# A change to a kernel

A Trainium2 kernel in raw Bass. Each change is traced through the code before it is run; then its result is given, and at the end why.

## The inputs

The reference program's inputs, by name, type and shape:

~~~text
L0_attn_x: float32 [2, 2048, 256]
L0_attn_rms_w: float32 [256]
L0_attn_Wf_w: float32 [256, 256]
L0_attn_Wf_b: float32 [256]
L0_attn_Wzg_w: float32 [256, 256]
L0_attn_Wz_w: float32 [256, 256]
L0_attn_Wga_w: float32 [256, 256]
L0_attn_Wgb_w: float32 [256, 256]
L0_attn_Wout_w: float32 [256, 256]
L0_attn_Wout_b: float32 [256]
L0_ffn_Wr: float32 [256, 4]
L0_ffn_br: float32 [4]
L0_ffn_Wg: float32 [4, 256, 1024]
L0_ffn_Wu: float32 [4, 256, 1024]
L0_ffn_Wd: float32 [4, 1024, 256]
L1_attn_W_in: float32 [1024, 256]
L1_attn_conv_w: float32 [512, 4]
L1_attn_conv_b: float32 [512]
L1_attn_W_x: float32 [160, 512]
L1_attn_W_dt: float32 [512, 128]
L1_attn_b_dt: float32 [512]
L1_attn_A_log: float32 [512, 16]
L1_attn_D: float32 [512]
L1_attn_W_out: float32 [256, 512]
L1_attn_b_out: float32 [256]
L1_ffn_weight: float32 [256, 256]
L1_ffn_bias: float32 [256]
~~~

## The kernel

This version passes the check below. Parts that the changes do not touch are left out, as marked.

~~~python
from contextlib import ExitStack
import concourse.bass as bass
from concourse import mybir
P = 128
B, T, D = 2, 2048, 256
KB = D // P
TILES = B * T // P
TPC = 4
CH = TPC * P
CPB = T // CH
CHUNKS = B * CPB
TPB = T // P
S0 = 256
SB = S0 // P
NE, FF = 4, 1024
FB = FF // P
HALF = FF // 2
SLOTS = TILES + NE - 1
ROWS = SLOTS + 1
DI, DS, DR, KC = 512, 16, 128, 4
DB = DI // P
XR = DR + 2 * DS
EPS = 1e-5
# ... lines 24 to 28 left out
ALU = mybir.AluOpType
ACT = mybir.ActivationFunctionType
AX_X = mybir.AxisListType.X
PROJ_F, PROJ_ZG, PROJ_Z, PROJ_GA, PROJ_GB = range(5)
G_XNT, G_X, G_OUT, G_Z01, G_DT, G_BC, G_DELTA, G_Z23, G_GATE, GROUPS = 0, 2, 6, 8, 10, 11, 12, 16, 18, 20
STATE_BUFS = 4
LAG = 2
SPLIT = 32
DA_BUFS = 2
def build(nc, a, out):
    with ExitStack() as ctx:
        def sem(name):
            return ctx.enter_context(nc.semaphore(name))
        def sb(stack, name, shape, dt=F32):
            return stack.enter_context(nc.sbuf_tensor(name, shape, dt))
        sorted_x = nc.dram_tensor("sorted_x", (ROWS * P, D), F32).ap()
        sorted_y = nc.dram_tensor("sorted_y", (SLOTS * P, D), F32).ap()
        c_rows = nc.dram_tensor("c_rows", (CHUNKS, DS, CH), F32).ap()
        mixed = nc.dram_tensor("mixed", (P, TILES, D), F32).ap()
        ident = sb(ctx, "ident", [P, P])
        ones = sb(ctx, "ones", [P, P])
        w_in = sb(ctx, "w_in", [P, KB, 2 * DI])
        w_x = sb(ctx, "w_x", [P, DB, DR + SPLIT + DS])
        pick = sb(ctx, "pick", [2 * SPLIT, DS], F32R)
        w_dt = sb(ctx, "w_dt", [P, DI])
        w_out = sb(ctx, "w_out", [P, DB, D])
# ... lines 55 to 104 left out
        bw_a = sb(l0, "bw_a", [P, KB])
        pick_f = sb(l0, "pick_f", [2 * SPLIT, DS])
        l0.close()
        l1 = ExitStack()
        xpad = sb(l1, "xpad", [P, DB, KC - 1 + CH])
        halo = [sb(l1, f"halo{b}", [P, DB, KC - 1]) for b in range(B)]
        z_silu = sb(l1, "z_silu", [P, DB, CH])
        xc = [sb(l1, f"xc{b}", [P, DB, CH]) for b in range(B)]
        delta = [sb(l1, f"delta{b}", [P, DB, CH]) for b in range(B)]
        du = [sb(l1, f"du{b}", [P, DB, CH]) for b in range(B)]
        bc_rows = sb(l1, "bc_rows", [2 * DS, CH])
        b_split = [sb(l1, f"b_split{b}", [2 * SPLIT, CH], F32R) for b in range(B)]
        g_silu = sb(l1, "g_silu", [P, TPC, D])
        x1 = [sb(l1, f"x1_{b}", [P, TPC, D]) for b in range(B)]
        carry1 = [sb(l1, f"carry1_{b}", [P, DS, DB]) for b in range(B)]
        dbu = [sb(l1, f"dbu{i}", [P, DB, CH]) for i in range(2)]
        hst = [sb(l1, f"hst{i}", [P, DB, CH]) for i in range(STATE_BUFS)]
        c_bc = sb(l1, "c_bc", [P, STATE_BUFS, CH])
        soft = sb(l1, "soft", [P, DB, CH])
        y_fin = sb(l1, "y_fin", [P, DB, CH])
        yg = sb(l1, "yg", [P, TPC, D])
        x_ld = soft[:, 0:2, :].rearrange("p a c -> p (a c)").rearrange("p (t d) -> p t d", d=D)
        mix1 = soft[:, 2:4, :].rearrange("p a c -> p (a c)").rearrange("p (t d) -> p t d", d=D)
        xn2T = [sb(l1, f"xn2T{b}", [P, KB, CH]) for b in range(B)]
        dt_sb = sb(l1, "dt_sb", [P, CH])
        o_st = sb(l1, "o_st", [P, TPC, D])
        st1 = sb(l1, "st1", [P, TPC, 6])
        ln1 = sb(l1, "ln1", [P, 8, TPC])
        l1.close()
        bank = [ctx.enter_context(nc.psum_tensor(f"bank{i}", [P, 512], F32)) for i in range(8)]
        ld_x = [sem(f"ld_x{i}") for i in range(2)]
# ... lines 136 to 192 left out
        m_full = sem("m_full")
        m_free = sem("m_free")
        x1_kept = sem("x1_kept")
        tap_ready = sem("tap_ready")
# ... lines 197 to 199 left out
        a_pre = sem("a_pre")
        delta_ready = sem("delta_ready")
        du_ready = sem("du_ready")
        scan_set = sem("scan_set")
        b_spread = sem("b_spread")
        b_high = sem("b_high")
        pick_ready = sem("pick_ready")
        c_stored = sem("c_stored")
        c_loaded = [sem(f"c_loaded{i}") for i in range(2)]
        dA_ready = sem("dA_ready")
        dbu_ready = sem("dbu_ready")
        scan_done = sem("scan_done")
        carry_done = sem("carry_done")
        hc_ready = sem("hc_ready")
        y_added = sem("y_added")
        gates_ready = sem("gates_ready")
        skip_added = sem("skip_added")
        y_ready = sem("y_ready")
        out_mul = sem("out_mul")
        out_ready = sem("out_ready")
        stored = sem("stored")
        def group(turn, g):
            return GROUPS * (turn + 1) + g
        block = ctx.enter_context(nc.Block())
        def wait_past(eng, semaphore, value):
            if not isinstance(value, int) or value > 0:
                eng.wait_ge(semaphore, value)
        @block.sync
        def _(sp):
# ... lines 229 to 244 left out
            for t, name in ((w_in, "w_in"), (w_x, "w_x"), (w_dt, "w_dt"), (w_out, "w_out"), (bias1, "bias1"),
                            (cols1, "cols1"), (negA, "a_log"), (pick_f, "pick")):
                sp.dma_start(t[:], a[name]).then_inc(ld_w1, 16)
            with sp.Fori(0, CHUNKS) as c:
# ... lines 249 to 252 left out
            def load(j, u):
                sp.dma_start(xg[:, u, :], sorted_x[bass.ds(j * P, P), :]).then_inc(xg_loaded[u], 16)
            def store(j, u):
                sp.wait_ge(ye_ready, j + 1)
                sp.dma_start(sorted_y[bass.ds(j * P, P), :], ye[:, u, :]).then_inc(ye_stored[u], 16)
# ... lines 258 to 268 left out
            sp.wait_ge(ye_stored[1], 16 * (SLOTS // 2))
            sp.sem_inc(layer0_done, 1)
            sp.wait_ge(layer0_done, 5)
            def load_chunk(q, b, j):
                wait_past(sp, delta_ready, DB * q)
                sp.sem_inc(sp_passed, 1)
                sp.dma_start(x_ld, a["x"][:, bass.ds(b * TPB + j * TPC, TPC), :]).then_inc(x_in, 16)
                sp.dma_start(mix1, mixed[:, bass.ds(b * TPB + j * TPC, TPC), :]).then_inc(x_in, 16)
            def store_chunk(q, b, j):
                sp.wait_ge(out_ready, 2 * q + 2)
                sp.sem_inc(sp_passed, 1)
                sp.dma_start(out[:, bass.ds(b * TPB + j * TPC, TPC), :], o_st[:]).then_inc(stored, 16)
            def store_c(q):
                sp.wait_ge(m_free, group(q - 1, G_BC) + 1)
                sp.sem_inc(sp_passed, 1)
                sp.dma_start(c_rows[bass.ds(q, 1), :, :], bc_rows[DS:2 * DS, :]).then_inc(c_stored, 16)
            def load_c(q, m):
                if m == 0:
                    sp.wait_ge(c_stored, 16 * q + 16)
                    sp.sem_inc(sp_passed, 1)
                if m < 2:
                    wait_past(sp, hc_ready, DS * q + 2 * m - 2 if not isinstance(q, int) or q > 0 else 0)
                else:
                    sp.wait_ge(hc_ready, DS * q + 2 * m - 2)
                sp.sem_inc(sp_passed, 1)
                slot = 2 * m % STATE_BUFS
                src = c_rows[bass.ds(q, 1), 2 * m:2 * m + 2, :].broadcast_to([P, 2, CH])
                sp.dma_start(c_bc[:, slot:slot + 2, :], src).then_inc(c_loaded[m % 2], 16)
            def scan(q, b, j, ahead, before):
                for m in range(DS // 2):
                    load_c(q, m)
                    if m == 0 and ahead is not None:
                        load_chunk(q + 1, 1 - b, ahead)
                    if m == 5 and before:
                        store_chunk(q - 1, 1 - b, before[0])
                    if m == 6 and ahead is not None:
                        store_c(q + 1)
# ... lines 306 to 317 left out
        def _(pool):
# ... lines 319 to 326 left out
            with pool.Fori(0, CHUNKS) as c:
                pool.wait_ge(st_ready, c + 1)
                pool.sem_inc(pool_passed, 1)
                for i in range(TPC):
                    pool.indirect_dma_start(
# ... lines 332 to 336 left out
            def fetch_experts(q):
                pool.wait_ge(idx_ready, q + 1)
                wait_past(pool, x1_kept, q)
                pool.sem_inc(pool_passed, 1)
                for i in range(TPC):
                    pool.indirect_dma_start(
                        yg[:, i, :], None, sorted_y[:], bass.IndirectOffsetOnAxis(idx4[:, i:i + 1], 0),
                    ).then_inc(y_in, 16)
            def rstd(q):
                pool.wait_ge(var1_ready, q + 1)
                pool.tensor_tensor(ln1[:, 5, :], ln1[:, 4, :], neg_half[:, 0:TPC], ALU.pow).then_inc(rstd1_ready, 1)
            def make_delta(q, b, d):
                pool.wait_ge(soft_ready, 2 * q + 2)
                pool.tensor_tensor(delta[b][:, d, :], delta[b][:, d, :], soft[:, d, :],
                                   ALU.add).then_inc(delta_ready, 1)
            def make_du(q, b, d):
                pool.wait_ge(delta_ready, DB * q + d + 1)
                pool.tensor_tensor(du[b][:, d, :], delta[b][:, d, :], xc[b][:, d, :],
                                   ALU.mult).then_inc(du_ready, 1)
            def prepare(q, b, n):
                if n == 0:
# ... lines 358 to 369 left out
            def scan(q, b, ahead, fetch):
                for n in range(DS):
                    g = DS * q + n
                    pool.wait_ge(carry_done, g + 1)
                    pool.wait_ge(c_loaded[n // 2 % 2], 64 * q + 16 * (n // 4 + 1))
                    h = hst[n % STATE_BUFS]
                    c = c_bc[:, n % STATE_BUFS, :].unsqueeze(1).broadcast_to([P, DB, CH])
                    pool.tensor_tensor(h[:], h[:], c, ALU.mult).then_inc(hc_ready, 1)
                    if ahead:
                        prepare(q + 1, 1 - b, n)
                    if n == 14 and fetch:
                        fetch_experts(q + 2)
# ... lines 382 to 391 left out
        def _(act):
            act.wait_ge(ld_small, 16 * 6)
            def turn_normed(c):
                for k in range(KB):
                    act.wait_ge(xn_turned, KB * c + k + 1)
                    act.copy(xT[:, k, :], bank[k][:]).then_inc(xnT_ready, 1)
# ... lines 398 to 400 left out
            act.wait_ge(shifted, 1)
            act.activation(rt[:, 2], rt[:, 1], ACT.Exp).then_inc(exp_ready, 1)
            def mixer(c):
                for k in range(KB):
# ... lines 405 to 420 left out
            def turn_in(j):
                act.wait_ge(xg_turned, j + 1)
                act.copy(xgT, bank[0][:, 0:D]).then_inc(xgT_ready, 1)
            def gate(j, half):
                act.wait_ge(up_ready, 2 * j + half + 1)
                act.activation(silu_g[:, half, :], bank[1 + 2 * half][:], ACT.Silu).then_inc(silu_ready, 1)
            def turn_hidden(j, half):
                act.wait_ge(hid_turned, 2 * j + half + 1)
                act.copy(hidT[:, half * FB // 2:(half + 1) * FB // 2, :], bank[5 + half][:]).then_inc(hidT_ready, 1)
# ... lines 430 to 442 left out
            act.wait_ge(ld_w1, 16 * 8)
            act.activation(negA[:], negA[:], ACT.Exp).then_inc(a_pre, 1)
            act.wait_ge(a_pre, 1)
            act.mul(negA[:], negA[:], -1.0).then_inc(a_pre, 1)
            for k in range(KB):
                act.wait_ge(bw_turned, k + 1)
                act.copy(bwT[:, k, :], bank[6 + k][:, 0:D]).then_inc(bwT_ready, 1)
            act.wait_ge(a_pre, 2)
            act.wait_ge(bwT_ready, KB)
            act.sem_inc(layer0_done, 1)
            act.wait_ge(layer0_done, 5)
            M = bank[7]
            def take(turn, g):
                act.wait_ge(m_full, group(turn, g) + 1)
            def silus(q, b, j, prepares, gates):
                if prepares:
                    act.wait_ge(y_in, 64 * (q + 1) + 64)
                    for i in range(TPC):
                        act.activation(yg[:, i, :], yg[:, i, :], ACT.Silu,
                                       scale=top_w[:, bass.ds((1 - b) * TPB + j * TPC + i, 1)]).then_inc(y_silu, 1)
                if gates:
                    act.wait_ge(m_free, group(q - 1, G_GATE) + 2)
                    act.activation(z_silu[:], z_silu[:], ACT.Silu).then_inc(gates_ready, 1)
                    act.activation(g_silu[:], g_silu[:], ACT.Silu).then_inc(gates_ready, 1)
            def turn_xn2(t, b, k):
                take(t, G_XNT + k)
                act.copy(xn2T[b][:, k, :], M[:]).then_inc(m_free, 1)
            def x_half(t, d):
                take(t, G_X + d)
                act.wait_ge(v_pre, PRE_STEPS * (t + 1) + PRE_HALO)
                act.copy(xpad[:, d, KC - 1:], M[:]).then_inc(m_free, 1)
                act.wait_ge(m_free, group(t, G_X + d) + 1)
                act.activation(soft[:, d, :], xpad[:, d, 0:CH], ACT.Copy, scale=cols1[:, d, 0:1]).then_inc(tap_ready, 1)
            def raw_out(t, h):
                take(t, G_OUT + h)
                if h == 0:
                    wait_past(act, stored, 16 * (t - 1))
                act.copy(o_st[:, 2 * h:2 * h + 2, :], M[:]).then_inc(m_free, 1)
            def z_half(t, d):
                take(t, (G_Z01 if d < 2 else G_Z23 - 2) + d)
                if d == 0:
                    wait_past(act, y_ready, DB * t)
                act.copy(z_silu[:, d, :], M[:]).then_inc(m_free, 1)
            def gate_half(t, h):
                take(t, G_GATE + h)
                if h == 0:
                    wait_past(act, out_mul, 2 * t)
                act.copy(g_silu[:, 2 * h:2 * h + 2, :], M[:]).then_inc(m_free, 1)
            def silu_conv(q, b):
                for d in range(DB):
                    act.wait_ge(conv_ready, DB * q + d + 1)
                    act.activation(xc[b][:, d, :], soft[:, d, :], ACT.Silu,
                                   bias=cols1[:, d, KC:KC + 1]).then_inc(xc_ready, 1)
            def dt_rows(t):
                take(t, G_DT)
                act.copy(dt_sb[:], M[:]).then_inc(m_free, 1)
            def bc(t, b):
                take(t, G_BC)
                act.copy(bc_rows[:], M[0:2 * DS, :])
                act.copy(b_split[b][0:DS, :], M[0:DS, :])
                act.copy(b_split[b][SPLIT:SPLIT + DS, :], M[SPLIT:SPLIT + DS, :]).then_inc(b_high, 1)
            def softplus(t, b, d):
                take(t, G_DELTA + d)
                act.activation(soft[:, d, :], M[:], ACT.Abs, bias=cols1[:, d, KC + 1:KC + 2]).then_inc(a_pre, 1)
                act.activation(delta[b][:, d, :], M[:], ACT.Relu,
                               bias=cols1[:, d, KC + 1:KC + 2]).then_inc(m_free, 1)
            def log_part(q):
                act.wait_ge(a_pre, 2 + DB * (q + 1))
                act.activation(soft[:], soft[:], ACT.Exp, scale=-1.0).then_inc(soft_ready, 1)
                act.wait_ge(soft_ready, 2 * q + 1)
                act.activation(soft[:], soft[:], ACT.Ln, bias=ones[:, 0:1]).then_inc(soft_ready, 1)
            def slot(t, b, k, prepares, gates, before):
                if prepares:
                    if k in (6, 7):
                        turn_xn2(t, 1 - b, k - 6)
                    if 8 <= k < 8 + DB:
                        x_half(t, k - 8)
                    if k == 14:
                        silu_conv(t + 1, 1 - b)
                    if k == 16:
                        dt_rows(t)
                    if k == 17:
                        bc(t, 1 - b)
                    if 19 <= k < 19 + DB:
                        softplus(t, 1 - b, k - 19)
                    if k == 23:
                        log_part(t + 1)
                if before and k in (12, 13):
                    raw_out(t, k - 12)
                if gates:
                    if k in (14, 15):
                        z_half(t, k - 14)
                    if k in (23, 24):
                        z_half(t, k - 21)
                    if k in (25, 26):
                        gate_half(t, k - 25)
            def scan(q, b, j, before):
                ahead = j is not None
                for n in range(DS):
                    g = DS * q + n
                    for d in range(DB):
                        u = DB * g + d
                        if n == 0:
                            act.wait_ge(delta_ready, DB * q + d + 1)
                        act.wait_ge(scan_done, u + 1)
                        act.activation(bank[4 + u_bank(d)][:], delta[b][:, d, :], ACT.Exp,
                                       scale=negA[:, d, n:n + 1]).then_inc(dA_ready, 1)
                        if d == 1:
                            slot(q, b, 2 * n, ahead, True, before)
                    slot(q, b, 2 * n + 1, ahead, True, before)
                    if n == 0:
                        silus(q, b, j, ahead, before)
# ... lines 555 to 568 left out
        def _(v):
            steps = [0]
            def then(ins):
                steps[0] += 1
                ins.then_inc(v0, 1)
                v.wait_ge(v0, steps[0])
# ... lines 575 to 581 left out
            then(v.tensor_scalar(mean0[:], mean0[:], 0.5, None, ALU.mult))
            then(v.tensor_tensor(tmp0[:, 2, :], me, mo, ALU.subtract))
            then(v.scalar_tensor_tensor(tmp0[:, 2, :], tmp0[:, 2, :], 0.25, tmp0[:, 2, :], ALU.mult, ALU.mult))
            then(v.tensor_tensor(tmp0[:, 3, :], qe, qo, ALU.add))
# ... lines 586 to 594 left out
            def normed_tiles(c):
                wait_past(v, xn_turned, KB * c)
                for i in range(TPC):
                    t = c * TPC + i
                    v.tensor_scalar(xn_st[:, i, :], x_sb[:, bass.ds(t, 1), :], mean0[:, bass.ds(t, 1)],
                                    rstd0[:, bass.ds(t, 1)], ALU.subtract, ALU.mult).then_inc(xn_ready, 1)
            normed_tiles(0)
            with v.Fori(1, CHUNKS) as c:
                normed_tiles(c)
            def per_tile(x):
                return x.unsqueeze(2).broadcast_to([P, TILES, NE])
            def per_expert(x):
                return x.unsqueeze(1).broadcast_to([P, TILES, NE])
            br, prio = small[:, 0:NE], small[:, NE:2 * NE]
            steps128 = small[:, 2 * NE:2 * NE + TILES]
# ... lines 610 to 614 left out
            then(v.tensor_reduce(rs[:, 0, :], logits, AX_X, ALU.max))
            v.tensor_tensor(shift, logits, per_tile(rs[:, 0, :]), ALU.subtract).then_inc(shifted, 1)
            then(v.tensor_tensor(eq, logits, per_tile(rs[:, 0, :]), ALU.is_equal))
            then(v.tensor_tensor(eq, eq, per_expert(prio), ALU.mult))
# ... lines 619 to 630 left out
            cmp = rt[:, 7].rearrange("p t e -> p (t e)").rearrange("p (e t) -> p e t", e=NE)
            then(v.tensor_tensor(cmp, cnt.unsqueeze(2).broadcast_to([P, NE, TILES]),
                                 steps128.unsqueeze(1).broadcast_to([P, NE, TILES]), ALU.is_gt))
            nt, end, start = rs[:, 4, 0:NE], rs[:, 5, 0:NE], rs[:, 6, 0:NE]
            then(v.tensor_reduce(nt, cmp, AX_X, ALU.add))
            then(v.tensor_tensor_scan(end, rs[:, 3, 0:NE], nt, 0.0, ALU.mult, ALU.add))
            then(v.tensor_tensor(start, end, nt, ALU.subtract))
            then(v.tensor_tensor(cum, cum, tot, ALU.subtract))
            then(v.tensor_tensor(cum, cum, rank_ps, ALU.add))
            then(v.scalar_tensor_tensor(cum, per_expert(start), float(P), cum, ALU.mult, ALU.add))
# ... lines 641 to 644 left out
            ef = eidf[:, :, 0:NE - 1]
            then(v.tensor_tensor(ef, slot_no.unsqueeze(2).broadcast_to([1, n_slot, NE - 1]),
                                 start[0:1, 1:NE].unsqueeze(1).broadcast_to([1, n_slot, NE - 1]), ALU.is_ge))
            then(v.tensor_reduce(eidf[:, :, NE - 1], ef, AX_X, ALU.add))
            v.tensor_copy(eid[:], eidf[:, :, NE - 1]).then_inc(eid_ready, 1)
            v.wait_ge(ld_w0, 32)
            then(v.tensor_copy(wo_b[:, 0], wo_f[:]))
            then(v.tensor_tensor(wo_r, wo_f[:], wo_b[:, 0], ALU.subtract))
            then(v.tensor_copy(wo_b[:, 1], wo_r))
            then(v.tensor_tensor(wo_r, wo_r, wo_b[:, 1], ALU.subtract))
            then(v.tensor_copy(wo_b[:, 2], wo_r))
            def mixer(c, b):
                k = [0]
                def chain(ins):
                    k[0] += 1
                    ins.then_inc(v_l0, 1)
                    return c * L0_STEPS + k[0]
                wait_past(v, scattered, 64 * c)
                wait_past(v, mix_added, 2 * c)
                for i in range(TPC):
                    t = c * TPC + i
                    v.tensor_scalar(xn_st[:, i, :], x_sb[:, bass.ds(t, 1), :], mean0[:, bass.ds(t, 1)],
                                    rstd0[:, bass.ds(t, 1)], ALU.subtract, ALU.mult)
                    v.tensor_scalar(xr_st[:, i, :], x_sb[:, bass.ds(t, 1), :], mean0[:, bass.ds(t, 1)],
                                    rr0[:, bass.ds(t, 1)], ALU.subtract, ALU.mult)
                v.tensor_copy(idx4[:], dest_u[:, bass.ds(c * TPC, TPC)]).then_inc(st_ready, 1)
                for s in range(SB):
# ... lines 672 to 702 left out
            def hidden(j, half):
                v.wait_ge(silu_ready, 2 * j + half + 1)
                v.tensor_tensor(hid[:, half, :], silu_g[:, half, :], bank[2 + 2 * half][:],
                                ALU.mult).then_inc(hid_ready, 1)
            def result(j, u, waits):
                v.wait_ge(down_ready, j + 1)
                if waits is not None:
                    v.wait_ge(ye_stored[u], waits)
                v.tensor_copy(ye[:, u, :], bank[7][:, 0:D]).then_inc(ye_ready, 1)
# ... lines 712 to 731 left out
            for k in range(KB):
                then(v.scalar_tensor_tensor(bw_t[:, k, :], bw_t[:, k, :], bw_a[:, k:k + 1], bw_w[:, k, :],
                                            ALU.mult, ALU.subtract))
            v.tensor_tensor(bw_t[:], bw_t[:], bw_w, ALU.add).then_inc(bw_ready, 1)
            v.wait_ge(ld_w1, 16 * 8)
            v.tensor_copy(pick[:], pick_f[:]).then_inc(pick_ready, 1)
            v.wait_ge(pick_ready, 1)
            v.wait_ge(bw_ready, 1)
            v.sem_inc(layer0_done, 1)
            v.wait_ge(layer0_done, 5)
            M = bank[7]
            for b in range(B):
                v.memset(carry1[b][:], 0.0).then_inc(scan_set, 1)
                v.memset(halo[b][:], 0.0).then_inc(scan_set, 1)
                v.memset(b_split[b][:].bitcast(F32), 0.0).then_inc(scan_set, 1)
            v.wait_ge(scan_set, 6)
            def at(q, step):
                return PRE_STEPS * q + step
            def places(q, b, j):
                wait_past(v, y_in, 64 * q)
                v.tensor_copy(idx4[:], dest_u[:, bass.ds(b * TPB + j * TPC, TPC)]).then_inc(idx_ready, 1)
            def residual(q, b):
# ... lines 754 to 764 left out
                v.tensor_tensor(ln1[:, 0, :], me, mo, ALU.add)
                v.tensor_tensor(ln1[:, 1, :], me, mo, ALU.subtract)
                v.tensor_tensor(ln1[:, 2, :], qe, qo, ALU.add).then_inc(v_pre, 1)
                v.wait_ge(v_pre, at(q, 8))
# ... lines 769 to 773 left out
            def normed(q):
                v.wait_ge(rstd1_ready, q + 1)
                for i in range(TPC):
                    ins = v.tensor_scalar(x_ld[:, i, :], yg[:, i, :], ln1[:, 3, i:i + 1], ln1[:, 5, i:i + 1],
                                          ALU.subtract, ALU.mult)
                ins.then_inc(xn2_ready, 1)
            def conv(q, b, d):
                v.wait_ge(tap_ready, DB * q + d + 1)
                for k in range(1, KC):
                    v.wait_ge(v_pre, at(q, 9 + (KC - 2) * d + k - 1))
                    v.scalar_tensor_tensor(soft[:, d, :], xpad[:, d, k:k + CH], cols1[:, d, k:k + 1],
                                           soft[:, d, :], ALU.mult, ALU.add
                                           ).then_inc(v_pre if k < KC - 1 else conv_ready, 1)
            def low_part(q, b):
                v.wait_ge(b_high, q + 1)
                low = b_split[b][SPLIT:SPLIT + DS, :]
                v.tensor_tensor(low, M[SPLIT:SPLIT + DS, :], low.bitcast(F32), ALU.subtract).then_inc(m_free, 1)
            def keep_x1(q, b):
                wait_past(v, out_ready, 2 * (q - 1))
                v.tensor_copy(x1[b][:], yg[:]).then_inc(x1_kept, 1)
            def slot(q, b, k, ahead, before):
                if ahead:
                    if k == 2:
                        residual(q + 1, 1 - b)
                    if k == 4:
                        normed(q + 1)
                    if 11 <= k < 11 + DB:
                        conv(q + 1, 1 - b, k - 11)
                    if k == 15:
                        v.tensor_copy(halo[1 - b][:], xpad[:, :, CH:CH + KC - 1])
                    if k == 17:
                        low_part(q + 1, 1 - b)
                if before:
                    if k == 4:
                        finish(q - 1, 1 - b)
                    if k == 15:
                        result1(q - 1, 1 - b)
                if ahead and k == 16:
                    keep_x1(q + 1, 1 - b)
            def finish(q, b):
                v.wait_ge(y_added, DS * q + DS + STATE_BUFS)
                v.wait_ge(gates_ready, 2 * q + 2)
                wait_past(v, m_free, group(q, G_OUT) + 2 if not isinstance(q, int) or q > 0 else 0)
                for d in range(DB):
                    v.scalar_tensor_tensor(y_fin[:, d, :], xc[b][:, d, :], cols1[:, d, KC + 2:KC + 3], bank[d][:],
                                           ALU.mult, ALU.add).then_inc(skip_added, 1)
                for d in range(DB):
                    v.wait_ge(skip_added, DB * q + d + 1)
                    v.tensor_tensor(y_fin[:, d, :], y_fin[:, d, :], z_silu[:, d, :], ALU.mult).then_inc(y_ready, 1)
            def result1(q, b):
                for h in range(2):
                    two = slice(2 * h, 2 * h + 2)
                    v.wait_ge(m_free, group(q + 1, G_OUT + h) + 1)
                    v.tensor_tensor(o_st[:, two, :], o_st[:, two, :], g_silu[:, two, :], ALU.mult).then_inc(out_mul, 1)
                    v.wait_ge(out_mul, 2 * q + h + 1)
                    v.tensor_tensor(o_st[:, two, :], o_st[:, two, :], x1[b][:, two, :],
                                    ALU.add).then_inc(out_ready, 1)
            def scan(q, b, ahead, before, fetch_j):
                for n in range(DS):
                    g = DS * q + n
                    if n == 0:
                        v.wait_ge(du_ready, DB * q + DB)
                    v.wait_ge(b_spread, g + 1)
                    v.tensor_tensor(dbu[n % 2][:], du[b][:],
                                    bank[6][:].unsqueeze(1).broadcast_to([P, DB, CH]), ALU.mult
                                    ).then_inc(dbu_ready, 1)
                    slot(q, b, 2 * n, ahead, before)
                    v.wait_ge(dbu_ready, g + 1)
                    h = hst[n % STATE_BUFS]
                    v.wait_ge(y_added, g + 1)
                    for d in range(DB):
                        u = DB * g + d
                        v.wait_ge(dA_ready, u + 1)
                        v.tensor_tensor_scan(h[:, d, :], bank[4 + u_bank(d)][:], dbu[n % 2][:, d, :],
                                             carry1[b][:, n, d:d + 1], ALU.mult, ALU.add).then_inc(scan_done, 1)
                    v.wait_ge(scan_done, DA_BUFS + DB * g + DB)
                    v.tensor_copy(carry1[b][:, n, :], h[:, :, CH - 1]).then_inc(carry_done, 1)
                    slot(q, b, 2 * n + 1, ahead, before)
                    if n == 9 and fetch_j is not None:
                        places(q + 2, b, fetch_j)
            v.sem_inc(scan_done, DA_BUFS)
            places(0, 0, 0)
            for k in range(2 * DS):
# ... lines 857 to 868 left out
        def _(pe):
# ... lines 870 to 932 left out
            def turn_in(j, u, loads):
                pe.wait_ge(xg_loaded[u], 16 * loads)
                for k in range(KB):
                    ins = pe.transpose(bank[0][:, k * P:(k + 1) * P], xg[:, u, k * P:(k + 1) * P], ident[:])
                ins.then_inc(xg_turned, 1)
            def up(j, e, half):
                if half == 0:
                    pe.wait_ge(xgT_ready, j + 1)
                for n, w in enumerate((w_g, w_u)):
                    for k in range(KB):
                        ins = pe.matmul(bank[1 + 2 * half + n][:], xgT[:, k, :],
                                        w[:, bass.ds(e * (KB * FF) + (k * FF + half * HALF), HALF)],
                                        start=(k == 0), stop=(k == KB - 1))
                ins.then_inc(up_ready, 1)
            def turn_hidden(j, half):
                pe.wait_ge(hid_ready, 2 * j + half + 1)
                for i in range(FB // 2):
                    ins = pe.transpose(bank[5 + half][:, i * P:(i + 1) * P], hid[:, half, i * P:(i + 1) * P],
                                       ident[:])
                ins.then_inc(hid_turned, 1)
            def down(j, e):
                pe.wait_ge(hidT_ready, 2 * j + 2)
                wait_past(pe, ye_ready, j)
                for i in range(FB):
                    ins = pe.matmul(bank[7][:, 0:D], hidT[:, i, :], w_d[:, bass.ds(e * (FB * D) + i * D, D)],
                                    start=(i == 0), stop=(i == FB - 1))
                ins.then_inc(down_ready, 1)
            def expert(j):
                return pe.value_load(eid[0:1, bass.ds(j, 1)], min_val=0, max_val=NE - 1)
            turn_in(0, 0, 1)
            e0 = expert(0)
# ... lines 964 to 967 left out
            def pair(jj):
                for u in range(2):
                    j = 1 + 2 * jj + u
                    e = expert(j)
                    up(j, e, 0)
                    turn_hidden(j - 1, 1)
                    up(j, e, 1)
                    turn_in(j + 1, u, jj + 2)
                    down(j - 1, expert(j - 1))
                    turn_hidden(j, 0)
# ... lines 978 to 985 left out
                for o in range(KB):
                    ins = pe.transpose(bank[6 + k][:, o * P:(o + 1) * P], bw_t[:, o, k * P:(k + 1) * P], ident[:])
                ins.then_inc(bw_turned, 1)
            pe.wait_ge(bwT_ready, KB)
            pe.sem_inc(layer0_done, 1)
            pe.wait_ge(layer0_done, 5)
            M = bank[7]
            def claim(turn, g):
                wait_past(pe, m_free, group(turn, g))
            def skip(turn, g, n):
                wait_past(pe, m_free, group(turn, g))
                pe.sem_inc(m_full, n)
                pe.sem_inc(m_free, n)
            def turn_xn2(t, k):
                pe.wait_ge(xn2_ready, t + 2)
                claim(t, G_XNT + k)
                for i in range(TPC):
                    ins = pe.transpose(M[:, i * P:(i + 1) * P], x_ld[:, i, k * P:(k + 1) * P], ident[:])
                ins.then_inc(m_full, 1)
            def in_proj(t, b, e, g):
                claim(t, g)
                for k in range(KB):
                    ins = pe.matmul(M[:], w_in[:, k, e * P:(e + 1) * P], xn2T[b][:, k, :],
                                    start=(k == 0), stop=(k == KB - 1))
                ins.then_inc(m_full, 1)
            def x_half(t, b, d):
                if d == 0:
                    pe.wait_ge(m_free, group(t, G_XNT) + 2)
                in_proj(t, b, d, G_X + d)
            def z_half(t, b, d):
                in_proj(t, b, DB + d, (G_Z01 if d < 2 else G_Z23 - 2) + d)
            def gate_half(t, b, h):
                claim(t, G_GATE + h)
                for i in range(2):
                    o, r = M[:, i * D:(i + 1) * D], (2 * h + i) * P
                    pe.matmul(o, ones[0:1, :], bias1[:, 0, :], start=True, stop=False)
                    for k in range(KB):
                        ins = pe.matmul(o, xn2T[b][:, k, r:r + P], bwT[:, k, :], start=False, stop=(k == KB - 1))
                ins.then_inc(m_full, 1)
            def low_rank(t, b, g, lo, n):
                pe.wait_ge(xc_ready, DB * (t + 1) + DB)
                claim(t, g)
                for d in range(DB):
                    ins = pe.matmul(M[0:n, :], w_x[:, d, lo:lo + n], xc[b][:, d, :], start=(d == 0),
                                    stop=(d == DB - 1))
                ins.then_inc(m_full, 1)
            def dt(t, d):
                claim(t, G_DELTA + d)
                pe.matmul(M[:], w_dt[:, d * P:(d + 1) * P], dt_sb[:], start=True, stop=True).then_inc(m_full, 1)
            def out_proj(t, h):
                pe.wait_ge(y_ready, DB * t)
                claim(t, G_OUT + h)
                for i in range(2):
                    o, r = M[:, i * D:(i + 1) * D], (2 * h + i) * P
                    pe.matmul(o, ones[0:1, :], bias1[:, 1, :], start=True, stop=False)
                    for d in range(DB):
                        ins = pe.matmul(o, y_fin[:, d, r:r + P], w_out[:, d, :], start=False,
                                        stop=(d == DB - 1))
                ins.then_inc(m_full, 1)
            def slot(t, b, k, prepares, gates, before):
                if prepares:
                    if k in (5, 6):
                        turn_xn2(t, k - 5)
                    if 7 <= k < 7 + DB:
                        x_half(t, 1 - b, k - 7)
                    if k == 15:
                        low_rank(t, 1 - b, G_DT, 0, DR)
                    if k == 16:
                        low_rank(t, 1 - b, G_BC, DR, SPLIT + DS)
                    if 18 <= k < 18 + DB:
                        dt(t, k - 18)
                elif k in (5, 15):
                    skip(t, *((G_XNT, G_OUT - G_XNT) if k == 5 else (G_DT, G_Z23 - G_DT)))
                if before and k in (11, 12):
                    out_proj(t, k - 11)
                if not before and k == 11:
                    skip(t, G_OUT, 2)
                if gates:
                    if k in (13, 14):
                        z_half(t, b, k - 13)
                    if k in (22, 23):
                        z_half(t, b, k - 20)
                    if k in (24, 25):
                        gate_half(t, b, k - 24)
                elif k in (13, 22):
                    skip(t, *((G_Z01, 2) if k == 13 else (G_Z23, 4)))
            def spread(q, b, n):
                g = DS * q + n
                if n == 0:
                    pe.wait_ge(m_free, group(q - 1, G_BC) + 1)
                wait_past(pe, dbu_ready, g)
                pe.matmul(bank[6][:], pick[:, n:n + 1].broadcast_to([2 * SPLIT, P]), b_split[b][:],
                          start=True, stop=True).then_inc(b_spread, 1)
            def add_up(q, n, blocks):
                g = DS * q + n
                if blocks[0] == 0:
                    pe.wait_ge(hc_ready, g + 1)
                    if n == 0:
                        wait_past(pe, skip_added, DB * q)
                for d in blocks:
                    ins = pe.matmul(bank[d][:], ident[:], hst[n % STATE_BUFS][:, d, :], start=(n == 0),
                                    stop=(n == DS - 1))
                if blocks[-1] == DB - 1:
                    ins.then_inc(y_added, 1)
            def scan(q, b, ahead, before):
                for n in range(DS):
                    if n == 0:
                        spread(q, b, 0)
                    if n + 1 < DS:
                        spread(q, b, n + 1)
                    for half in range(2):
                        slot(q, b, 2 * n + half, ahead, True, before)
                        blocks = range(half * DB // 2, (half + 1) * DB // 2)
                        if n >= LAG:
                            add_up(q, n - LAG, blocks)
                        elif before:
                            add_up(q - 1, DS + n - LAG, blocks)
            pe.sem_inc(y_added, STATE_BUFS)
            for k in range(2 * DS):
                slot(-1, 1, k, True, False, False)
# ... lines 1106 to 1112 left out
            for n in range(DS - LAG, DS):
                add_up(CHUNKS - 1, n, range(DB))
            skip(CHUNKS, G_XNT, G_OUT - G_XNT)
            for h in range(2):
                out_proj(CHUNKS, h)
L0_SB = 5
L0_STEPS = SB * L0_SB
PRE_HALO = 1
PRE_STEPS = 9 + DB * (KC - 2)
def u_bank(d):
    return d % DA_BUFS
def kernel(L0_attn_x, L0_attn_rms_w, L0_attn_Wf_w, L0_attn_Wf_b, L0_attn_Wzg_w, L0_attn_Wz_w, L0_attn_Wga_w,
           L0_attn_Wgb_w, L0_attn_Wout_w, L0_attn_Wout_b, L0_ffn_Wr, L0_ffn_br, L0_ffn_Wg, L0_ffn_Wu, L0_ffn_Wd,
           L1_attn_W_in, L1_attn_conv_w, L1_attn_conv_b, L1_attn_W_x, L1_attn_W_dt, L1_attn_b_dt, L1_attn_A_log,
           L1_attn_D, L1_attn_W_out, L1_attn_b_out, L1_ffn_weight, L1_ffn_bias):
    import numpy as np
    import concourse.bacc as bacc
    from concourse.bass_utils import run_bass_kernel_spmd
    def rows(w):
        w = np.asarray(w)
        return np.swapaxes(w.reshape(w.shape[0] // P, P, *w.shape[1:]), 0, 1)
    def spread(r):
        r = np.asarray(r)
        return np.broadcast_to(r, (P, *r.shape))
    wt = [rows(np.asarray(w).T) for w in (L0_attn_Wf_w, L0_attn_Wzg_w, L0_attn_Wz_w, L0_attn_Wga_w, L0_attn_Wgb_w)]
    experts = [np.stack([rows(np.asarray(w)[e]) for e in range(NE)], 1).reshape(P, -1)
               for w in (L0_ffn_Wg, L0_ffn_Wu, L0_ffn_Wd)]
    consts = np.concatenate([np.arange(NE, 0, -1), P * np.arange(TILES), np.arange(SLOTS + 1)]).astype(np.float32)
    w_xT = np.asarray(L1_attn_W_x).T
    w_xT = np.concatenate([w_xT, w_xT[:, DR:DR + DS]], 1)
    arrays = {
        "x": rows(np.asarray(L0_attn_x).reshape(B * T, D)),
        "cols0": np.stack([rows(L0_attn_rms_w), rows(L0_attn_Wf_b)], 2),
        "w_r": rows(L0_ffn_Wr),
        "tri": np.triu(np.ones((P, P), np.float32), 1),
        "small": np.concatenate([spread(L0_ffn_br), spread(consts)], 1),
        "bias0": np.asarray(L0_attn_Wout_b).reshape(1, D),
        "ident": np.eye(P, dtype=np.float32),
        "w0": np.stack(wt, 1),
        "wo": rows(np.asarray(L0_attn_Wout_w).T),
        "w_g": experts[0], "w_u": experts[1], "w_d": experts[2],
        "w_in": rows(np.asarray(L1_attn_W_in).T),
        "w_x": rows(w_xT),
        "pick": np.kron(np.ones((2, 1)), np.eye(SPLIT, DS)).astype(np.float32),
        "w_dt": np.asarray(L1_attn_W_dt).T,
        "w_out": rows(np.asarray(L1_attn_W_out).T),
        "bias1": np.stack([np.asarray(L1_ffn_bias), np.asarray(L1_attn_b_out)])[None],
        "cols1": np.concatenate([rows(L1_attn_conv_w)] + [rows(c)[:, :, None] for c in
                                (L1_attn_conv_b, L1_attn_b_dt, L1_attn_D)], 2),
        "a_log": rows(L1_attn_A_log),
        "bw_w": rows(L1_ffn_weight),
    }
    nc = bacc.Bacc("TRN2", target_bir_lowering=False, num_devices=1)
    ins, aps = {}, {}
    for name, x in arrays.items():
        x = np.ascontiguousarray(x)
        ins[f"in_{name}"] = x
        aps[name] = nc.dram_tensor(f"in_{name}", x.shape, mybir.dt.from_np(x.dtype), kind="ExternalInput").ap()
    out = nc.dram_tensor("out_0", (P, TILES, D), F32, kind="ExternalOutput").ap()
    build(nc, aps, out)
    r = run_bass_kernel_spmd(nc, [ins], core_ids=[0])
    got = r.results[0]["out_0"]
    return np.ascontiguousarray(np.swapaxes(got, 0, 1)).reshape(B, T, D)
~~~

## The check

Each version is built for the chip and then run in the instruction-level simulator with its race detector on. The run must end, and the outputs must be finite and agree with the reference within bounds. A version can fail by a data race, a semaphore race, a deadlock, NaN or inf, wrong values, a read of memory that it has not written, or a refusal by the build. The simulator fills memory that was never written with NaN and refuses most reads of bytes that still belong to an earlier tile. The race detector takes semaphore waits and drains, with what follows from them, as order. Queue order serves between TensorE's matmuls and transposes, except in the row-tile case below; on another engine it does not order a compute instruction's write after an earlier compute instruction's read, whatever the distance. It also counts as data races, when nothing orders them, two engines on one PSUM bank and 32-partition quadrant, reads included; two matmuls from different row tiles of one tiling mode into one bank and quadrant; and two Pool instructions in which different Q7 cores both read or both write the same 16 partitions, the cores being counted from each operand's start partition. A wait on an engine's compute instruction covers its earlier compute instructions. Most reads of SBUF or PSUM bytes last written under another tensor's name are refused, padding included.

## Change 1, to the kernel above

~~~diff
--- before.py
+++ after.py
@@ -34,7 +34,7 @@
 STATE_BUFS = 4
 LAG = 2
 SPLIT = 32
-DA_BUFS = 2
+DA_BUFS = DB
 def build(nc, a, out):
     with ExitStack() as ctx:
         def sem(name):
@@ -123,6 +123,7 @@
         soft = sb(l1, "soft", [P, DB, CH])
         y_fin = sb(l1, "y_fin", [P, DB, CH])
         yg = sb(l1, "yg", [P, TPC, D])
+        dA = sb(l1, "dA", [P, DA_BUFS, CH])
         x_ld = soft[:, 0:2, :].rearrange("p a c -> p (a c)").rearrange("p (t d) -> p t d", d=D)
         mix1 = soft[:, 2:4, :].rearrange("p a c -> p (a c)").rearrange("p (t d) -> p t d", d=D)
         xn2T = [sb(l1, f"xn2T{b}", [P, KB, CH]) for b in range(B)]
@@ -218,6 +219,8 @@
         out_mul = sem("out_mul")
         out_ready = sem("out_ready")
         stored = sem("stored")
+        def shared(g):
+            return bank[6 + g % 2]
         def group(turn, g):
             return GROUPS * (turn + 1) + g
         block = ctx.enter_context(nc.Block())
@@ -451,9 +454,9 @@
             act.wait_ge(bwT_ready, KB)
             act.sem_inc(layer0_done, 1)
             act.wait_ge(layer0_done, 5)
-            M = bank[7]
             def take(turn, g):
                 act.wait_ge(m_full, group(turn, g) + 1)
+                return shared(g)
             def silus(q, b, j, prepares, gates):
                 if prepares:
                     act.wait_ge(y_in, 64 * (q + 1) + 64)
@@ -465,26 +468,26 @@
                     act.activation(z_silu[:], z_silu[:], ACT.Silu).then_inc(gates_ready, 1)
                     act.activation(g_silu[:], g_silu[:], ACT.Silu).then_inc(gates_ready, 1)
             def turn_xn2(t, b, k):
-                take(t, G_XNT + k)
+                M = take(t, G_XNT + k)
                 act.copy(xn2T[b][:, k, :], M[:]).then_inc(m_free, 1)
             def x_half(t, d):
-                take(t, G_X + d)
+                M = take(t, G_X + d)
                 act.wait_ge(v_pre, PRE_STEPS * (t + 1) + PRE_HALO)
                 act.copy(xpad[:, d, KC - 1:], M[:]).then_inc(m_free, 1)
                 act.wait_ge(m_free, group(t, G_X + d) + 1)
                 act.activation(soft[:, d, :], xpad[:, d, 0:CH], ACT.Copy, scale=cols1[:, d, 0:1]).then_inc(tap_ready, 1)
             def raw_out(t, h):
-                take(t, G_OUT + h)
+                M = take(t, G_OUT + h)
                 if h == 0:
                     wait_past(act, stored, 16 * (t - 1))
                 act.copy(o_st[:, 2 * h:2 * h + 2, :], M[:]).then_inc(m_free, 1)
             def z_half(t, d):
-                take(t, (G_Z01 if d < 2 else G_Z23 - 2) + d)
+                M = take(t, (G_Z01 if d < 2 else G_Z23 - 2) + d)
                 if d == 0:
                     wait_past(act, y_ready, DB * t)
                 act.copy(z_silu[:, d, :], M[:]).then_inc(m_free, 1)
             def gate_half(t, h):
-                take(t, G_GATE + h)
+                M = take(t, G_GATE + h)
                 if h == 0:
                     wait_past(act, out_mul, 2 * t)
                 act.copy(g_silu[:, 2 * h:2 * h + 2, :], M[:]).then_inc(m_free, 1)
@@ -494,15 +497,17 @@
                     act.activation(xc[b][:, d, :], soft[:, d, :], ACT.Silu,
                                    bias=cols1[:, d, KC:KC + 1]).then_inc(xc_ready, 1)
             def dt_rows(t):
-                take(t, G_DT)
+                M = take(t, G_DT)
                 act.copy(dt_sb[:], M[:]).then_inc(m_free, 1)
             def bc(t, b):
-                take(t, G_BC)
+                M = take(t, G_BC)
                 act.copy(bc_rows[:], M[0:2 * DS, :])
                 act.copy(b_split[b][0:DS, :], M[0:DS, :])
                 act.copy(b_split[b][SPLIT:SPLIT + DS, :], M[SPLIT:SPLIT + DS, :]).then_inc(b_high, 1)
             def softplus(t, b, d):
-                take(t, G_DELTA + d)
+                if d == 0:
+                    act.wait_ge(m_free, group(t, G_BC) + 1)
+                M = take(t, G_DELTA + d)
                 act.activation(soft[:, d, :], M[:], ACT.Abs, bias=cols1[:, d, KC + 1:KC + 2]).then_inc(a_pre, 1)
                 act.activation(delta[b][:, d, :], M[:], ACT.Relu,
                                bias=cols1[:, d, KC + 1:KC + 2]).then_inc(m_free, 1)
@@ -545,7 +550,7 @@
                         if n == 0:
                             act.wait_ge(delta_ready, DB * q + d + 1)
                         act.wait_ge(scan_done, u + 1)
-                        act.activation(bank[4 + u_bank(d)][:], delta[b][:, d, :], ACT.Exp,
+                        act.activation(dA[:, d, :], delta[b][:, d, :], ACT.Exp,
                                        scale=negA[:, d, n:n + 1]).then_inc(dA_ready, 1)
                         if d == 1:
                             slot(q, b, 2 * n, ahead, True, before)
@@ -739,7 +744,6 @@
             v.wait_ge(bw_ready, 1)
             v.sem_inc(layer0_done, 1)
             v.wait_ge(layer0_done, 5)
-            M = bank[7]
             for b in range(B):
                 v.memset(carry1[b][:], 0.0).then_inc(scan_set, 1)
                 v.memset(halo[b][:], 0.0).then_inc(scan_set, 1)
@@ -787,7 +791,8 @@
             def low_part(q, b):
                 v.wait_ge(b_high, q + 1)
                 low = b_split[b][SPLIT:SPLIT + DS, :]
-                v.tensor_tensor(low, M[SPLIT:SPLIT + DS, :], low.bitcast(F32), ALU.subtract).then_inc(m_free, 1)
+                v.tensor_tensor(low, shared(G_BC)[SPLIT:SPLIT + DS, :], low.bitcast(F32),
+                                ALU.subtract).then_inc(m_free, 1)
             def keep_x1(q, b):
                 wait_past(v, out_ready, 2 * (q - 1))
                 v.tensor_copy(x1[b][:], yg[:]).then_inc(x1_kept, 1)
@@ -804,7 +809,7 @@
                     if k == 17:
                         low_part(q + 1, 1 - b)
                 if before:
-                    if k == 4:
+                    if k == 2:
                         finish(q - 1, 1 - b)
                     if k == 15:
                         result1(q - 1, 1 - b)
@@ -829,14 +834,17 @@
                     v.tensor_tensor(o_st[:, two, :], o_st[:, two, :], x1[b][:, two, :],
                                     ALU.add).then_inc(out_ready, 1)
             def scan(q, b, ahead, before, fetch_j):
+                def inputs(n):
+                    v.wait_ge(b_spread, DS * q + n + 1)
+                    v.tensor_tensor(dbu[n % 2][:], du[b][:],
+                                    bank[4 + n % 2][:].unsqueeze(1).broadcast_to([P, DB, CH]), ALU.mult
+                                    ).then_inc(dbu_ready, 1)
+                v.wait_ge(du_ready, DB * q + DB)
+                inputs(0)
                 for n in range(DS):
                     g = DS * q + n
-                    if n == 0:
-                        v.wait_ge(du_ready, DB * q + DB)
-                    v.wait_ge(b_spread, g + 1)
-                    v.tensor_tensor(dbu[n % 2][:], du[b][:],
-                                    bank[6][:].unsqueeze(1).broadcast_to([P, DB, CH]), ALU.mult
-                                    ).then_inc(dbu_ready, 1)
+                    if n + 1 < DS:
+                        inputs(n + 1)
                     slot(q, b, 2 * n, ahead, before)
                     v.wait_ge(dbu_ready, g + 1)
                     h = hst[n % STATE_BUFS]
@@ -844,7 +852,7 @@
                     for d in range(DB):
                         u = DB * g + d
                         v.wait_ge(dA_ready, u + 1)
-                        v.tensor_tensor_scan(h[:, d, :], bank[4 + u_bank(d)][:], dbu[n % 2][:, d, :],
+                        v.tensor_tensor_scan(h[:, d, :], dA[:, d, :], dbu[n % 2][:, d, :],
                                              carry1[b][:, n, d:d + 1], ALU.mult, ALU.add).then_inc(scan_done, 1)
                     v.wait_ge(scan_done, DA_BUFS + DB * g + DB)
                     v.tensor_copy(carry1[b][:, n, :], h[:, :, CH - 1]).then_inc(carry_done, 1)
@@ -989,21 +997,21 @@
             pe.wait_ge(bwT_ready, KB)
             pe.sem_inc(layer0_done, 1)
             pe.wait_ge(layer0_done, 5)
-            M = bank[7]
             def claim(turn, g):
-                wait_past(pe, m_free, group(turn, g))
+                wait_past(pe, m_free, group(turn, g) - 1)
+                return shared(g)
             def skip(turn, g, n):
                 wait_past(pe, m_free, group(turn, g))
                 pe.sem_inc(m_full, n)
                 pe.sem_inc(m_free, n)
             def turn_xn2(t, k):
                 pe.wait_ge(xn2_ready, t + 2)
-                claim(t, G_XNT + k)
+                M = claim(t, G_XNT + k)
                 for i in range(TPC):
                     ins = pe.transpose(M[:, i * P:(i + 1) * P], x_ld[:, i, k * P:(k + 1) * P], ident[:])
                 ins.then_inc(m_full, 1)
             def in_proj(t, b, e, g):
-                claim(t, g)
+                M = claim(t, g)
                 for k in range(KB):
                     ins = pe.matmul(M[:], w_in[:, k, e * P:(e + 1) * P], xn2T[b][:, k, :],
                                     start=(k == 0), stop=(k == KB - 1))
@@ -1015,7 +1023,7 @@
             def z_half(t, b, d):
                 in_proj(t, b, DB + d, (G_Z01 if d < 2 else G_Z23 - 2) + d)
             def gate_half(t, b, h):
-                claim(t, G_GATE + h)
+                M = claim(t, G_GATE + h)
                 for i in range(2):
                     o, r = M[:, i * D:(i + 1) * D], (2 * h + i) * P
                     pe.matmul(o, ones[0:1, :], bias1[:, 0, :], start=True, stop=False)
@@ -1024,17 +1032,17 @@
                 ins.then_inc(m_full, 1)
             def low_rank(t, b, g, lo, n):
                 pe.wait_ge(xc_ready, DB * (t + 1) + DB)
-                claim(t, g)
+                M = claim(t, g)
                 for d in range(DB):
                     ins = pe.matmul(M[0:n, :], w_x[:, d, lo:lo + n], xc[b][:, d, :], start=(d == 0),
                                     stop=(d == DB - 1))
                 ins.then_inc(m_full, 1)
             def dt(t, d):
-                claim(t, G_DELTA + d)
+                M = claim(t, G_DELTA + d)
                 pe.matmul(M[:], w_dt[:, d * P:(d + 1) * P], dt_sb[:], start=True, stop=True).then_inc(m_full, 1)
             def out_proj(t, h):
                 pe.wait_ge(y_ready, DB * t)
-                claim(t, G_OUT + h)
+                M = claim(t, G_OUT + h)
                 for i in range(2):
                     o, r = M[:, i * D:(i + 1) * D], (2 * h + i) * P
                     pe.matmul(o, ones[0:1, :], bias1[:, 1, :], start=True, stop=False)
@@ -1073,8 +1081,8 @@
                 g = DS * q + n
                 if n == 0:
                     pe.wait_ge(m_free, group(q - 1, G_BC) + 1)
-                wait_past(pe, dbu_ready, g)
-                pe.matmul(bank[6][:], pick[:, n:n + 1].broadcast_to([2 * SPLIT, P]), b_split[b][:],
+                wait_past(pe, dbu_ready, g - 1)
+                pe.matmul(bank[4 + n % 2][:], pick[:, n:n + 1].broadcast_to([2 * SPLIT, P]), b_split[b][:],
                           start=True, stop=True).then_inc(b_spread, 1)
             def add_up(q, n, blocks):
                 g = DS * q + n
@@ -1091,8 +1099,9 @@
                 for n in range(DS):
                     if n == 0:
                         spread(q, b, 0)
-                    if n + 1 < DS:
-                        spread(q, b, n + 1)
+                        spread(q, b, 1)
+                    if n + 2 < DS:
+                        spread(q, b, n + 2)
                     for half in range(2):
                         slot(q, b, 2 * n + half, ahead, True, before)
                         blocks = range(half * DB // 2, (half + 1) * DB // 2)
@@ -1119,8 +1128,6 @@
 L0_STEPS = SB * L0_SB
 PRE_HALO = 1
 PRE_STEPS = 9 + DB * (KC - 2)
-def u_bank(d):
-    return d % DA_BUFS
 def kernel(L0_attn_x, L0_attn_rms_w, L0_attn_Wf_w, L0_attn_Wf_b, L0_attn_Wzg_w, L0_attn_Wz_w, L0_attn_Wga_w,
            L0_attn_Wgb_w, L0_attn_Wout_w, L0_attn_Wout_b, L0_ffn_Wr, L0_ffn_br, L0_ffn_Wg, L0_ffn_Wu, L0_ffn_Wd,
            L1_attn_W_in, L1_attn_conv_w, L1_attn_conv_b, L1_attn_W_x, L1_attn_W_dt, L1_attn_b_dt, L1_attn_A_log,
~~~

### Trace

1. Hunks in order.
- `DA_BUFS` goes from 2 to `DB` = 4.
- `dA` [P, 4, 512] is new in SBUF.
- `shared(g)` gives bank 6 for even groups and bank 7 for odd ones.
- ACT: `take` returns that bank for every consumer; `softplus` gains a wait on `m_free`; Exp writes `dA` instead of banks 4/5.
- DVE: `M` goes; `low_part` reads `shared(G_BC)`; `finish` moves from k=4 to k=2; `inputs(n)` runs one step ahead, from bank 4 + n%2; the scan reads `dA`.
- PE: `claim` waits for one group fewer and returns a bank; `spread` targets banks 4/5, waits for one step fewer and runs two ahead.
- `u_bank` is removed.

2. Space. `dA` adds 8192 bytes. The printed l1 tensors, with it, come to:
- xpad 8240, halo 96, z_silu 8192, xc/delta/du 49152: 65680.
- bc_rows 2048, b_split 4096, g_silu 4096, x1 8192, carry1 512: 84624.
- dbu 16384, hst 32768, c_bc 8192, soft 8192, y_fin 8192, yg 4096: 162448.
- dA 8192, xn2T 8192, dt_sb 2048, o_st 4096, st1 and ln1 224: 185200.

The printed persistent ones (ident, ones, w_in, w_x, pick, w_dt, w_out) take 18240, giving 203440. The Trainium skill's SBUF page leaves about 208 KiB, or 212992 bytes, usable. The remaining 9552 must hold tensors whose declarations are left out. From their uses, `bwT` needs 2048, `bias1` 2048, and negA, cols1, top_w, dest_u and similar some hundreds. That suggests about 4.6 KB spare, but the total cannot be closed.

3. Can the two-bank rotation overwrite an unread group? `GROUPS` is 20, even, so parity holds across turns. `claim` waits for `m_free >= group - 1`, hence groups up to G-2 freed, provided frees arrive in order. G=2 in turn 0: group is 22, wait 21, so group 20 (bank 6) is freed. G=0 in turn 1: wait 39, so group 38 (gate 0, bank 6) is freed. In turn -1 the first two values are -1 and 0, which `wait_past` skips; layer 0's uses of those banks lie behind `layer0_done`.

4. Are frees in order? All come from ACT in group order, except BC (DVE) and skips (PE). DT's copy precedes the `b_high` increment on ACT, and `low_part` waits on `b_high`; a wait on an engine's compute instruction covers its earlier compute instructions, so DT's free precedes BC's. DELTA 0 could be freed before BC, now that both may be outstanding. The added `act.wait_ge(m_free, group(t, G_BC) + 1)` stops that. `skip` still waits for the full `group(turn, g)`, so nothing is outstanding when PE adds to `m_full` and `m_free`. Prologue: OUT waits for 6, Z01 for 8, Z23 for 16, leaving 20. Order holds, so each count names one set of increments.

5. Did any data dependence ride on the old, stronger claim?
- `dt(t, 0)` reads `dt_sb`: it waits for relative 11, meaning groups 0 to 10 freed, with DT at 10. That is exactly enough.
- `x_half` at d=0 has its own wait for `G_XNT` + 2, covering both halves of `xn2T`.
- `low_rank` for BC waits on `xc_ready`.
- `out_proj` waits on `y_ready`.
- `z_half` and `gate_half` read `xn2T[b]`, completed a turn earlier.
- `spread` at n=0 waits for BC + 1, which DVE's low half supplies.
- `x_half` on ACT waits for its own free before the tap, and ordered frees keep that exact.

6. Bank conflicts. DVE's `low_part` reads bank 7 (11 is odd). PE may then write DELTA 0 in bank 6, while DELTA 1 in bank 7 waits for relative 12, which includes BC. ACT's own read of BC ended before `b_high`. Accumulation uses banks 0-3, `spread` 4/5, groups 6/7. The PSUM page of the Trainium skill places collisions at bank and quadrant, and these sets are disjoint in banks.

7. `spread`. For n it waits for `dbu_ready >= g - 1`, so input g-2, the last reader of bank 4 + n%2, is done. With q=0: n=0 and n=1 need no wait, n=2 waits for 1. With q=1: n=0 waits for 15, covering input 14 in bank 4; n=1 waits for 16. DVE waits for `b_spread` at `DS * q + n + 1` before reading. The last trip issues nothing, since `n + 2 < DS` fails at 14.

8. `dbu` has two buffers: does `inputs(n + 1)` overwrite what scan n-1 reads? The same engine's queue does not order that. Iteration n-1, however, ends with `v.wait_ge(scan_done, DA_BUFS + DB * g + DB)`, all four of its scans. At n=0, `dbu[1]` was read by the previous chunk's n=15, which was waited for likewise. The read of `dbu[n % 2]` still follows `dbu_ready >= g + 1`.

9. `dA`. ACT block u waits for `scan_done >= u + 1`, with 4 pre-added: u=4 needs 5, so scan 0, last reader of slot 0, is done. u=0..3 pass on the initial 4. DVE waits for `dA_ready >= u + 1`, so every byte is written under `dA`'s name first. Both SBUF tensors of the scan and the carry start at partition 0, so the VectorE page's mixed-quadrant hang does not apply.

10. Does `finish` at k=2 deadlock? It sits in DVE n=1 and needs sixteen sums of chunk q-1. PE adds n=14 in its trip 0 and n=15 in trip 1, before any slot that waits (the first is k=5). Ahead of them, `spread` 2 needs input 0 and `spread` 3 needs input 1, both issued by DVE in trip 0. Pool's product for n=15 belongs to the previous chunk. ACT's gate silus run after its n=0, and `residual`, already at k=2, waits nowhere printed on `finish`. Part of `residual` is left out. PE's reuse of banks 0-3 at n=2 waits on `skip_added`, and `y_fin` on the OUT frees.

11. Can running ahead close a cycle? DVE trip n needs `spread` n+1, issued at the head of PE trip n-1; PE trip n needs input n, issued in DVE trip n-1. At n=8 PE waits for input 8 from DVE trip 7, and DVE trip 9 needs `spread` 10 from PE trip 8, after PE slot 15. Slot 15 is also at PE's n=7, which needs conv from DVE's k=14 at n=7.

12. Correction to step 11: slot 15 belongs to PE trip 7 and precedes the head of trip 8. So DVE trip 9 depends on it, while `conv` at k=14 lies in DVE trip 7. No cycle. The new `softplus` wait at ACT trip 9 needs DVE's k=17 in trip 8, whose scans use `dA` blocks ACT issued before k=17.

13. Remaining names: printed uses of `u_bank` and `M` are all replaced.

14. No fault follows from the printed lines. The riskiest new access is DELTA 0 sharing the free count with BC, closed by `softplus`'s added wait. What stays open is the left-out part of the SBUF total. The forecast is that the run ends with matching outputs.

Verdict before the run: it passes the check (chance of passing: 87 in 100).

### Result

The version passed the check.

## Why change 1 passed

A near version failed with a semaphore race:

~~~text
SemaphoreRace: Activation (I-1232) increments semaphore 162:m_free from 12 to 13 and is not ordered after SP (I-170)'s wait for it >= 12, which can be met by DVE (I-3829) (incremented it to 12) and also by this update: on hardware the wait may pass after either.
~~~

From that version to this one:

~~~diff
--- before.py
+++ after.py
@@ -205,5 +205,4 @@
         b_spread = sem("b_spread")
         b_high = sem("b_high")
-        b_low = sem("b_low")
         pick_ready = sem("pick_ready")
         c_stored = sem("c_stored")
@@ -508,5 +507,5 @@
             def softplus(t, b, d):
                 if d == 0:
-                    act.wait_ge(b_low, t + 2)
+                    act.wait_ge(m_free, group(t, G_BC) + 1)
                 M = take(t, G_DELTA + d)
                 act.activation(soft[:, d, :], M[:], ACT.Abs, bias=cols1[:, d, KC + 1:KC + 2]).then_inc(a_pre, 1)
@@ -794,7 +793,5 @@
                 low = b_split[b][SPLIT:SPLIT + DS, :]
                 v.tensor_tensor(low, shared(G_BC)[SPLIT:SPLIT + DS, :], low.bitcast(F32),
-                                ALU.subtract).then_inc(b_low, 1)
-                v.wait_ge(b_low, q + 1)
-                v.sem_inc(m_free, 1)
+                                ALU.subtract).then_inc(m_free, 1)
             def keep_x1(q, b):
                 wait_past(v, out_ready, 2 * (q - 1))
~~~

The easiest break is the free count around group BC. With two banks, `claim` for DELTA 0 needs only `m_free` ≥ 11 in the prologue, so PE can fill bank 6 while DVE still reads BC in bank 7. BC is freed by DVE and DELTA 0 by ACT, so two engines could supply the count 12 that SP's `store_c` and PE's `spread` wait for (`group(q - 1, G_BC) + 1`).

`act.wait_ge(m_free, group(t, G_BC) + 1)` closes this. ACT cannot issue DELTA 0's freeing Relu until the count is 12, so only DVE can have made it 12.

In the near version ACT waited on `b_low`, which DVE's subtraction raised; DVE raised `m_free` only afterwards, by `v.sem_inc(m_free, 1)`. ACT could pass between the two and add its own increment first. The message shows this: DVE takes the count to 12, Activation takes it from 12 to 13, and SP's wait for 12 could be met by either. SP's instruction is likely `store_c(0)`, and Activation's the Relu of DELTA 0. The rule behind the message: an increment that a wait did not count, but that it could also be met by, must be ordered after that wait or after the increments that it counted. This version also puts the increment on the subtraction itself.

On a chip. No chip run of this version is shown, and a pass in the simulator leaves that open.

The trace in hindsight. The forecast was right. Step 4 decided it: frees must arrive in group order, DELTA 0 could overtake BC, and the added wait in `softplus` prevents it. Recounted for turn -1, BC's free makes 12 and DELTA 0's makes 13, as the message has it.

Step 10 is false in "both issued by DVE in trip 0": input 0 is issued by `inputs(0)` before the loop, and only input 1 in trip 0. The absence of a cycle still follows. Step 11's tangle was put right by step 12.

Step 2's total and step 10's view of `residual` rested on left-out lines; the build and the ended run settle the space and deadlock doubts for the simulator.

To carry over. When a rotation lets two groups be outstanding and different engines free them through one counting semaphore, check that the later free is ordered after the earlier one's increment, as by a wait for its count on that same semaphore, or after the waits that the earlier one's count meets. A wait on another semaphore raised before the counted increment does not order the counts.
